# A change to a kernel

A Trainium2 kernel in raw Bass. Each change is traced through the code before it is run; then its result is given, and at the end why.

## The inputs

From the reference program:

~~~python
kernel_name = 'mk_seq_preln_d1_jaxref_r4_4f69de'
~~~

The reference program's inputs, by name, type and shape:

~~~text
L0_attn_x: float32 [16, 1024, 256]
L0_attn_Wq: float32 [256, 256]
L0_attn_Wk: float32 [256, 256]
L0_attn_Wv: float32 [256, 256]
L0_attn_Wo: float32 [256, 256]
L0_ffn_ln_g: float32 [256]
L0_ffn_ln_b: float32 [256]
L0_ffn_Wr: float32 [256, 7]
L0_ffn_W1: float32 [7, 256, 1024]
L0_ffn_W3: float32 [7, 256, 1024]
L0_ffn_W2: float32 [7, 1024, 256]
L0_ffn_W1s: float32 [256, 1024]
L0_ffn_W3s: float32 [256, 1024]
L0_ffn_W2s: float32 [1024, 256]
~~~

## The kernel

This version passes the check below. Parts that the changes do not touch are left out, as marked.

~~~python
import concourse.bass as bass
from concourse import mybir
from contextlib import ExitStack
F32, BF16, FP16, I32 = mybir.dt.float32, mybir.dt.bfloat16, mybir.dt.float16, mybir.dt.int32
ALU = mybir.AluOpType
ACT = mybir.ActivationFunctionType
AX = mybir.AxisListType
P = 128
D = 256
FT = D // P
# ... lines 11 to 16 stand in the diff
EPS = 1e-5
MASKED = -1e30
class Signal:
    def __init__(self, nc, name, per, unit=1, credit=1):
        self.sem = nc.alloc_semaphore(name)
        self.per, self.unit, self.credit = per, unit, credit
    def start(self, engine):
        if self.credit:
            engine.sem_inc(self.sem, self.credit * self.per * self.unit)
    def after(self, batch, events):
        if isinstance(batch, int):
            value = ((batch + self.credit) * self.per + events) * self.unit
            assert value > 0
            return value
        return batch * (self.per * self.unit) + (self.credit * self.per + events) * self.unit
# ... lines 32 to 34 left out
    def sb(name, shape, dt):
        return ctx.enter_context(nc.sbuf_tensor(name, shape, dt))
    def ps(name, shape, dt=F32):
        return ctx.enter_context(nc.psum_tensor(name, shape, dt))
    return sb, ps
# ... lines 40 to 47 stand in the diff
    ctx = ExitStack()
    with nc.cleanup_on_exit(), ctx:
        sb, ps = tensors(ctx, nc)
# ... lines 51 to 53 left out
            return s
        signals = []
# ... lines 56 to 62 stand in the diff
            .rearrange("p (f n o) -> p f n o", f=FT, n=4)
        whi = sb("whi", [P, FT, 4, D], FP16)
        wlo = sb("wlo", [P, FT, 4, D], FP16)
# ... lines 66 to 75 left out
        q_tok = sb("q_tok", [P, HEADS, PIECES, HD], FP16)
        k_tok = sb("k_tok", [P, HEADS, PIECES, HD], FP16)
        k_st = sb("k_st", [P, PAIRS, COLS], FP16)
        q_ev = sb("q_ev", [P, PAIRS, COLS], FP16)
        q_od = sb("q_od", [P, PAIRS, COLS], FP16)
        v_sb = sb("v_sb", [P, NB, HEADS, 2 * HD], F32)
# ... lines 82 to 91 stand in the diff
        pgv = sb("pgv", [P, HEADS, HD], F32)
        den = sb("den", [P, HEADS], F32)
        rec = sb("rec", [P, HEADS], F32)
        onum = sb("onum", [P, HEADS, HD], F32)
        o_tok = sb("o_tok", [P, HEADS, HD], F32)
        ot_hi = sb("ot_hi", [P, FT, P], FP16)
# ... lines 98 to 117 left out
        bank_v = ps("bank_v", [P, 512])
        bank_m = ps("bank_m", [P, 512])
# ... lines 120 to 122 left out
        qk_ps = bank_qk[:, :].rearrange("p (t h d) -> p t h d", t=2, h=HEADS)
        kst_ps = bank_qk[:, :].bitcast(FP16).rearrange("p (j t) -> p j t", j=PAIRS)
        gat_ps = bank_qk[:, :].rearrange("p (h d) -> p h d", h=HEADS)
        v_ps = bank_v[:, 0:D].rearrange("p (h d) -> p h d", h=HEADS)
# ... lines 127 to 133 stand in the diff
        w_lo_done = nc.alloc_semaphore("w_lo_done")
        setup = nc.alloc_semaphore("setup")
        passed = nc.alloc_semaphore("passed")
        zeroed = nc.alloc_semaphore("zeroed")
        fin = nc.alloc_semaphore("fin")
        fin_dma = nc.alloc_semaphore("fin_dma")
        x_loaded = [sig(f"x_loaded{s}", 1, 16) for s in range(NB)]
        res_loaded = [sig(f"res_loaded{s}", 2, 16) for s in range(4)]
# ... lines 142 to 154 stand in the diff
        maxed = sig("maxed", PAIRS * NB)
        weighed = sig("weighed", PAIRS * NB)
        exped = sig("exped", PAIRS * NB)
# ... lines 158 to 167 left out
        def place(b, s, lag):
            q = s - lag
            batch = b + q // NB
            if isinstance(b, int) and not 0 <= batch < batches:
# ... lines 172 to 178 stand in the diff
            with engine.Fori(1, batches - 1) as b:
                for s in range(NB):
# ... lines 181 to 184 left out
        def cols(s, extra=0):
            return slice(HALF_W + s * P - extra, HALF_W + (s + 1) * P + extra)
        block = ctx.enter_context(nc.Block())
        @block.sync
        def _(sp):
# ... lines 190 to 198 left out
            def slot(b, s):
# ... lines 200 to 203 left out
                if at := place(b, s, LAG["out"] - 2):
                    c, t = at
                    sp.wait_ge(y_ready.sem, y_ready.after(c, t - 3))
                    sp.sem_inc(passed, 1)
                    sp.dma_start(x_res[:, t % 4, :], x_v[c, t]).then_inc(res_loaded[t % 4].sem, 16)
                if at := place(b, s, LAG["out"]):
                    c, t = at
                    sp.wait_ge(y_ready.sem, y_ready.after(c, t + 1))
                    sp.sem_inc(passed, 1)
                    sp.dma_start(y_v[c, t], y_sb[:, t % 2, :]).then_inc(y_stored[t % 2].sem, 16)
                if s == 5 and (at := place(b, s, NB)):
# ... lines 215 to 221 stand in the diff
            sp.wait_ge(shared_loaded, 48)
# ... lines 223 to 231 left out
        def _(pool):
# ... lines 233 to 235 left out
            G = nc.gpsimd
# ... lines 237 to 243 stand in the diff
            G.memset(one_col[:, :], 1.0).then_inc(setup, 1)
            G.memset(mhalf[:, :], -0.5).then_inc(setup, 1)
            G.memset(v_sb[:, :, :, :], 1.0).then_inc(setup, 1)
            pool.wait_ge(zeroed, 7)
            def fill(out, op, value, base, mult, pattern):
                return G.affine_select(out=out, in_=out, compare_op=op, fill=value, base=base,
                                       channel_multiplier=mult, pattern=pattern)
# ... lines 251 to 265 stand in the diff
                if at := place(b, s, LAG["stats"]):
                    c, t = at
                    pool.wait_ge(stats_done.sem, stats_done.after(c, t + 1))
                    pool.sem_inc(passed, 1)
                    G.tensor_scalar(ve[:, t % 2:t % 2 + 1], mv[:, t % 2, 1:2], EPS, None, ALU.add)\
# ... lines 271 to 275 left out
                if at := place(b, s, LAG["gather"]):
                    c, t = at
                    pool.wait_ge(pg_done.sem, pg_done.after(c, t + 1))
                    pool.wait_ge(v0_copied.sem, v0_copied.after(c, 1))
                    pool.wait_ge(num_done.sem, num_done.after(c, t))
                    G.tensor_tensor(pgv[:, :, :], v0[:, :, :],
                                    pg[:, t, :].unsqueeze(2).to_broadcast([P, HEADS, HD]), ALU.mult)\
                        .then_inc(pgv_done.sem, 1)
                    pool.wait_ge(num_done.sem, num_done.after(c, t + 1))
# ... lines 285 to 288 left out
                if s == 4 and (at := place(b, s, s)):
                    c = at[0]
                    pool.wait_ge(v_copied.sem, v_copied.after(c, 2))
                    pool.wait_ge(o0_done.sem, o0_done.after(c, 0))
                    pool.sem_inc(passed, 1)
                    G.tensor_copy(v_keep[:, :, :, :], v_sb[:, 0:2, :, 0:HD]).then_inc(v_kept.sem, 1)
            turns(pool, slot)
        @block.vector
        def _(dve):
            V = nc.vector
# ... lines 299 to 306 stand in the diff
                dve.wait_ge(w_hi_done, n + 1)
                V.tensor_tensor(wlo[:, :, n, :], wstage[:, :, n, :], whi[:, :, n, :], ALU.subtract)\
                    .then_inc(w_lo_done, 1)
            dve.wait_ge(setup, 13)
            def slot(b, s):
                if at := place(b, s, LAG["maxima"]):
                    c, t = at
                    dve.wait_ge(g_done.sem, g_done.after(c, t + 1))
                    dve.wait_ge(maxed.sem, maxed.after(c, PAIRS * (t + 1)))
# ... lines 316 to 332 stand in the diff
                    dve.wait_ge(g_done.sem, g_done.after(c, 0))
                    V.tensor_copy(k0[:, :], k_st[:, :, HALF_W]).then_inc(k0_copied.sem, 1)
                    dve.wait_ge(qst_copied.sem, qst_copied.after(c, 2))
                    dve.wait_ge(s0_done.sem, s0_done.after(c, 0))
                    V.tensor_copy(z_st[0:64, 0:PAIRS * HEADS:HEADS + 2], q_ev[0:64, :, HALF_W])
                    V.tensor_copy(z_st[64:P, 1:PAIRS * HEADS:HEADS + 2], q_od[64:P, :, HALF_W])\
                        .then_inc(z_copied.sem, 1)
                def stats():
                    if at := place(b, s, LAG["stats"]):
# ... lines 342 to 345 left out
                        dve.sem_inc(passed, 1)
                        V.bn_aggr(mv[:, t % 2, :], st[:, t % 2, :]).then_inc(stats_done.sem, 1)
                def norm():
                    if at := place(b, s, LAG["norm"]):
                        c, t = at
                        dve.wait_ge(rstd_done.sem, rstd_done.after(c, t + 1))
                        dve.wait_ge(spread.sem, spread.after(c, t - 1))
                        V.tensor_scalar(xn[:, t % 2, :], x_in[:, t, :], mv[:, t % 2, 0:1], rs[:, t % 2:t % 2 + 1],
                                        ALU.subtract, ALU.mult).then_inc(normed.sem, 1)
                def maxima(p):
                    if at := place(b, s, LAG["scores"]):
                        c, t = at
                        n = PAIRS * t + p
                        dve.wait_ge(scored.sem, scored.after(c, n + 1))
                        if p == 0:
                            dve.wait_ge(mf_done.sem, mf_done.after(c, t))
                        V.tensor_reduce(mx[:, 2 * p:2 * p + 2],
                                        bank_s[p % 2][:, 0:2 * WIN].rearrange("p (h k) -> p h k", h=2),
                                        AX.X, ALU.max).then_inc(maxed.sem, 1)
                def split_qk():
# ... lines 366 to 381 stand in the diff
                        dve.wait_ge(kst_done.sem, kst_done.after(c, t + 1))
                        if t == 0:
                            dve.wait_ge(s0_done.sem, s0_done.after(c, 0))
                        V.tensor_copy(k_st[:, :, cols(t)], kst_ps).then_inc(kst_copied.sem, 1)
                def split_o():
                    if at := place(b, s, LAG["out"]):
                        c, t = at
                        dve.wait_ge(ot_hi_done.sem, ot_hi_done.after(c, t + 1))
                        V.tensor_tensor(ot_lo[:, :, :], tr_ps, ot_hi[:, :, :], ALU.subtract).then_inc(ot_split.sem, 1)
                def split_x():
                    if at := place(b, s, LAG["spread"]):
                        c, t = at
                        dve.wait_ge(xt_hi_done.sem, xt_hi_done.after(c, t + 1))
                        V.tensor_tensor(xt_lo[:, :, :], tr_ps, xt_hi[:, :, :], ALU.subtract).then_inc(xt_split.sem, 1)
                def add_o(half):
                    if at := place(b, s, LAG["weigh"]):
                        c, t = at
                        dve.wait_ge(valued.sem, valued.after(c, 2 * t + half + 1))
                        src = bank_o[:, :].rearrange("p (g w) -> p g w", g=2)
                        dst = o_acc[:, 2 * half:2 * half + 2, s_of(t):s_of(t) + 2 * HALF_W]
                        dve.wait_ge(o_copied.sem, o_copied.after(c, 2 * t + half - 1))
                        if t == 0:
                            dve.wait_ge(gat_done.sem, gat_done.after(c, 2 - NB))
                            V.tensor_copy(dst, src[:, :, 0:2 * HALF_W]).then_inc(added.sem, 1)
                        else:
                            V.tensor_tensor(dst, src[:, :, 0:2 * HALF_W], dst, ALU.add).then_inc(added.sem, 1)
                def sums():
                    if at := place(b, s, LAG["gather"]):
# ... lines 410 to 416 left out
                        dve.wait_ge(den_done.sem, den_done.after(c, t + 1))
                        V.reciprocal(rec[:, :], den[:, :]).then_inc(num_done.sem, 1)
                def residual():
                    if at := place(b, s, LAG["out"]):
                        c, t = at
                        dve.wait_ge(wo_done.sem, wo_done.after(c, t + 1))
                        dve.wait_ge(res_loaded[t % 4].sem, res_loaded[t % 4].after(c, t // 4 + 1))
                        dve.wait_ge(y_stored[t % 2].sem, y_stored[t % 2].after(c, t // 2))
                        V.tensor_tensor(y_sb[:, t % 2, :], wo_ps, x_res[:, t % 4, :], ALU.add)\
                            .then_inc(y_ready.sem, 1)
                def copy_v0():
                    if s == 7 and (at := place(b, s, 7)):
                        c = at[0]
                        dve.wait_ge(v0_done.sem, v0_done.after(c, 1))
                        dve.wait_ge(pgv_done.sem, pgv_done.after(c, 0))
                        V.tensor_copy(v0[:, :, :], bank_m[:, 0:D].rearrange("p (h d) -> p h d", h=HEADS))\
                            .then_inc(v0_copied.sem, 1)
# ... lines 434 to 455 stand in the diff
                    dve.wait_ge(s0_copied.sem, s0_copied.after(c, 2))
                    V.tensor_reduce(m0[:, :], s0[:, :], AX.X, ALU.max).then_inc(m0_done.sem, 1)
                    dve.wait_ge(m0_done.sem, m0_done.after(c, 1))
                    V.tensor_scalar(nb0[:, :], m0[:, :], -SCALE, None, ALU.mult).then_inc(nb0_done.sem, 1)
                if s == 1 and (at := place(b, s, NB)):
# ... lines 461 to 465 left out
                    V.scalar_tensor_tensor(out=o0_all[:, :], in0=bank_m[0:HEADS, 0:D], scalar=r0[:, 0:1],
                                           in1=own[:, :, :].rearrange("p h d -> p (h d)"),
                                           op0=ALU.mult, op1=ALU.mult).then_inc(o0_scaled.sem, 1)
# ... lines 469 to 472 left out
            V.tensor_tensor(ot_lo[:, :, 0:batches], tr_ps[:, :, 0:batches], ot_hi[:, :, 0:batches],
                            ALU.subtract).then_inc(fin, 1)
# ... lines 475 to 478 left out
        def _(act):
            A = nc.scalar
            for n in range(4):
                act.wait_ge(w_in, 64)
                A.activation(whi[:, :, n, :], wstage[:, :, n, :], ACT.Copy).then_inc(w_hi_done, 1)
            act.wait_ge(setup, 13)
            def slot(b, s):
                def exps(p):
                    if at := place(b, s, LAG["weigh"]):
                        c, t = at
                        n = PAIRS * t + p
                        act.wait_ge(weighed.sem, weighed.after(c, n + 1))
                        act.wait_ge(valued.sem, valued.after(c, 2 * t + (p // 4) - (1 if p % 4 < 4 else 0)))
                        A.activation(pt[:, p % 4, :, :], bank_w[p % 2][:, 0:2 * WIN]
                                     .rearrange("p (h k) -> p h k", h=2), ACT.Exp, scale=SCALE)\
                            .then_inc(exped.sem, 1)
                def qk_high():
                    if at := place(b, s, LAG["project"]):
                        c, t = at
                        act.wait_ge(qk_done.sem, qk_done.after(c, t + 1))
# ... lines 499 to 505 stand in the diff
                    if at := place(b, s, LAG["project"]):
                        c, t = at
                        act.wait_ge(v_done.sem, v_done.after(c, t + 1))
                        if t < 2:
                            act.wait_ge(v_kept.sem, v_kept.after(c, 0))
                        else:
                            act.wait_ge(o0_done.sem, o0_done.after(c, 0))
                        act.wait_ge(v0_done.sem, v0_done.after(c, 0))
                        A.activation(v_sb[:, t, :, 0:HD], v_ps, ACT.Copy).then_inc(v_copied.sem, 1)
                def copy_q():
                    if at := place(b, s, LAG["project"]):
                        c, t = at
                        act.wait_ge(qst_done.sem, qst_done.after(c, t + 1))
                        if t == 0:
                            act.wait_ge(z_copied.sem, z_copied.after(c, 0))
                        A.activation(q_ev[0:64, :, cols(t)], qst_ps[0:64], ACT.Copy).then_inc(qst_copied.sem, 1)
                        A.activation(q_od[64:P, :, cols(t)], qst_ps[64:P], ACT.Copy).then_inc(qst_copied.sem, 1)
                def o_high():
                    if at := place(b, s, LAG["out"]):
                        c, t = at
                        act.wait_ge(otr_done.sem, otr_done.after(c, t + 1))
                        act.wait_ge(wo_done.sem, wo_done.after(c, t))
                        A.activation(ot_hi[:, :, :], tr_ps, ACT.Copy).then_inc(ot_hi_done.sem, 1)
                def x_high():
                    if at := place(b, s, LAG["spread"]):
                        c, t = at
                        act.wait_ge(spread.sem, spread.after(c, t + 1))
                        act.wait_ge(v_done.sem, v_done.after(c, t))
                        A.activation(xt_hi[:, :, :], tr_ps, ACT.Copy).then_inc(xt_hi_done.sem, 1)
                def weight0():
                    if at := place(b, s, LAG["maxima"]):
# ... lines 537 to 543 stand in the diff
                        act.wait_ge(added.sem, added.after(c, 2 * t + half + 1))
                        src = bank_o[:, :].rearrange("p (g w) -> p g w", g=2)
                        act.wait_ge(gat_done.sem, gat_done.after(c, t + 2 - NB))
                        A.activation(o_acc[:, 2 * half:2 * half + 2, t * P + 2 * HALF_W:t * P + WIN],
                                     src[:, :, 2 * HALF_W:WIN], ACT.Copy).then_inc(o_copied.sem, 1)
                last = place(b, s, NB)
                if s == 0 and last:
                    c = last[0]
                    for half in range(2):
                        act.wait_ge(s0_done.sem, s0_done.after(c, half + 1))
# ... lines 554 to 573 stand in the diff
                    act.wait_ge(p0t_done.sem, p0t_done.after(c, 0))
                    act.wait_ge(r0_done.sem, r0_done.after(c, 0))
                    A.activation(p0[:, :], s0[:, :], ACT.Exp, bias=nb0[:, 0:1], scale=SCALE, accum_out=l0[:, 0:1])\
# ... lines 577 to 583 left out
                if s == 1 and last:
# ... lines 585 to 587 left out
                    A.activation(o0[:, :], bank_m[0:1, 0:D], ACT.Copy).then_inc(o0_copied.sem, 1)
            turns(act, slot)
            act.wait_ge(fin, 1)
            A.activation(ot_hi[:, :, 0:batches], tr_ps[:, :, 0:batches], ACT.Copy).then_inc(fin, 1)
        @block.tensor
        def _(pe):
            T = nc.tensor
            pe.wait_ge(w_lo_done, 4)
            pe.wait_ge(setup, 13)
# ... lines 597 to 603 left out
            def slot(b, s):
                last = place(b, s, NB)
                if s == 0 and last:
                    c = last[0]
# ... lines 608 to 614 stand in the diff
                            mm = T.matmul(bank_m[0:HEADS, :], z_st[:, j * HEADS:(j + 1) * HEADS],
                                          k_st[:, j, HALF_W + half * 512:HALF_W + (half + 1) * 512],
                                          start=j == 0, stop=j == PAIRS - 1)
                        mm.then_inc(s0_done.sem, 1)
                def project():
                    if at := place(b, s, LAG["project"]):
                        c, t = at
                        pe.wait_ge(xt_split.sem, xt_split.after(c, t + 1))
                        pe.wait_ge(num_done.sem, num_done.after(c, t - LAG["gather"]))
                        halves(bank_qk[:, :], xt_hi, xt_lo, slice(0, 2)).then_inc(qk_done.sem, 1)
                        if prev := place(b, s - 1, LAG["out"]):
                            pe.wait_ge(y_ready.sem, y_ready.after(prev[0], prev[1] + 1))
                        halves(bank_v[:, 0:D], xt_hi, xt_lo, 2).then_inc(v_done.sem, 1)
                def scores(p):
                    if at := place(b, s, LAG["scores"]):
                        c, t = at
                        n = PAIRS * t + p
                        bank = bank_s[p % 2]
                        variant = 1 if t == 0 else 2 if t == NB - 1 else 0
                        if p == 0:
                            pe.wait_ge(kst_copied.sem, kst_copied.after(c, min(t + 2, NB)))
                            pe.wait_ge(qst_copied.sem, qst_copied.after(c, 2 * (t + 1)))
                        pe.wait_ge(maxed.sem, maxed.after(c, n - 1))
                        for i, q in enumerate((q_ev, q_od)):
                            T.matmul(bank[:, i * WIN:(i + 1) * WIN], q[:, p, cols(t)],
                                     k_st[:, p, cols(t, HALF_W)], start=i == 0, stop=False,
                                     skip_group_check=True)
                        T.matmul(bank[:, 0:2 * WIN], idb[:, :],
                                 band[:, variant, :].unsqueeze(1).to_broadcast([P, 2, WIN]), start=False, stop=True,
                                 skip_group_check=True).then_inc(scored.sem, 1)
                def weigh(p):
                    if at := place(b, s, LAG["weigh"]):
                        c, t = at
# ... lines 648 to 663 stand in the diff
                def values(g):
                    if at := place(b, s, LAG["weigh"]):
                        c, t = at
                        if g == 0:
                            pe.wait_ge(v_copied.sem, v_copied.after(c, t + 1))
                        if g % 2 == 0:
                            pe.wait_ge(o_copied.sem, o_copied.after(c, 2 * t + g // 2))
                        pe.wait_ge(exped.sem, exped.after(c, PAIRS * t + 2 * g + 2))
                        for i in range(4):
                            h = 4 * g + i
                            mm = T.matmul(bank_o[32 * i:32 * i + 32, (g % 2) * 256:(g % 2) * 256 + WIN],
                                          v_sb[:, t, h, :], pt[:, (h // 2) % 4, h % 2, :], start=True, stop=True)
                        if g % 2:
                            mm.then_inc(valued.sem, 1)
                def rows_of_o():
                    if at := place(b, s, LAG["out"]):
# ... lines 680 to 686 stand in the diff
                            mm = T.transpose(tr_ps[:, f, :], o_tok[:, 8 * f:8 * f + 8, :].rearrange("p h d -> p (h d)"),
                                             id32[:, :])
                        mm.then_inc(otr_done.sem, 1)
# ... lines 690 to 701 stand in the diff
                        pe.wait_ge(qk_split.sem, qk_split.after(c, t + 1))
                        for j in range(PAIRS):
                            mm = T.transpose(kst_ps[:, j, :], k_tok[:, 2 * j:2 * j + 2].rearrange("p h r d -> p (h r d)"),
                                             id16[:, :])
                        mm.then_inc(kst_done.sem, 1)
                def stack_q():
                    if at := place(b, s, LAG["project"]):
                        c, t = at
                        pe.wait_ge(v_copied.sem, v_copied.after(c, t + 1))
                        for j in range(PAIRS):
                            mm = T.transpose(qst_ps[:, j, :], q_tok[:, 2 * j:2 * j + 2].rearrange("p h r d -> p (h r d)"),
                                             id16[:, :])
                        mm.then_inc(qst_done.sem, 1)
                def gather():
                    if at := place(b, s, LAG["gather"]):
                        c, t = at
                        pe.wait_ge(o_copied.sem, o_copied.after(c, 2 * min(t + 2, NB)))
                        if prev := place(b, s, LAG["project"]):
                            pe.wait_ge(kst_copied.sem, kst_copied.after(prev[0], prev[1] + 1))
                        for g in range(4):
                            mm = T.transpose(bank_qk[:, g * P:(g + 1) * P], o_acc[:, g, cols(t)], id32[:, :])
                        mm.then_inc(gat_done.sem, 1)
                def out():
                    if at := place(b, s, LAG["out"]):
                        c, t = at
                        pe.wait_ge(ot_split.sem, ot_split.after(c, t + 1))
                        if prev := place(b, s, LAG["project"]):
                            pe.wait_ge(qst_copied.sem, qst_copied.after(prev[0], 2 * (prev[1] + 1)))
                        halves(wo_ps, ot_hi, ot_lo, 3).then_inc(wo_done.sem, 1)
                def spread_x():
                    if at := place(b, s, LAG["spread"]):
# ... lines 733 to 739 stand in the diff
                            mm = T.transpose(tr_ps[:, f, :], xn[:, t % 2, f * P:(f + 1) * P], id32[:, :])
                        mm.then_inc(spread.sem, 1)
                def key0():
                    if at := place(b, s, LAG["scores"]):
                        c, t = at
                        pe.wait_ge(k0_copied.sem, k0_copied.after(c, 1))
                        if prev := place(b, s, LAG["spread"]):
                            pe.wait_ge(xt_split.sem, xt_split.after(prev[0], prev[1] + 1))
                        for j in range(PAIRS):
                            for i, q in enumerate((q_ev, q_od)):
                                mm = T.matmul(g_ps[:, 2 * j + i:2 * j + i + 1], q[:, j, cols(t)], k0[:, j:j + 1],
                                              start=True, stop=True)
                        mm.then_inc(g_done.sem, 1)
                def first_values():
# ... lines 754 to 784 stand in the diff
                    c = last[0]
                    pe.wait_ge(p0_done.sem, p0_done.after(c, 1))
                    if prev := place(b, s, LAG["spread"]):
                        pe.wait_ge(xt_split.sem, xt_split.after(prev[0], prev[1] + 1))
                    pe.sem_inc(passed, 1)
# ... lines 790 to 801 left out
                    pe.sem_inc(passed, 1)
# ... lines 803 to 838 left out
def shared_ffn(nc, W, persist, w_loaded, y, g, b_, wr, ew1, ew3, ew2, z, out, ew_loaded):
# ... lines 840 to 848 left out
    with nc.cleanup_on_exit(), ctx:
        sb, ps = tensors(ctx, nc)
# ... lines 851 to 880 left out
        setup = nc.alloc_semaphore("f_setup")
        passed = nc.alloc_semaphore("f_passed")
# ... lines 883 to 891 left out
        (up_a, up_b, gated, u_done, g_done, g_hi_done, g_split, down_done) = [sig("f_" + n, FC * NCH) for n in (
            "up_a", "up_b", "gated", "u_done", "g_done", "g_hi_done", "g_split", "down_done")]
        block = ctx.enter_context(nc.Block())
        def place(b, s, lag):
            q = s - lag
            batch = b + q // NCH
            if isinstance(b, int) and not 0 <= batch < batches:
                return None
            return batch, q % NCH
# ... lines 901 to 987 left out
        def _(dve):
# ... lines 989 to 1001 left out
            def slot(b, s):
                def stats():
# ... lines 1004 to 1014 left out
                def norm():
                    if at := place(b, s, -1):
                        c, t = at
                        dve.wait_ge(fac_done.sem, fac_done.after(c, t + 1))
                        dve.wait_ge(z_stored.sem, z_stored.after(c, t))
                        dve.wait_ge(turned.sem, turned.after(c, FT * t))
                        for j in range(CB):
                            i = V.tensor_scalar(z_sb[:, j], y_in[:, t, j], mv[:, j, 0:1], fac[:, j:j + 1],
                                                ALU.subtract, ALU.mult)
                        i.then_inc(z_ready.sem, 1)
# ... lines 1025 to 1065 left out
        def _(act):
            A = nc.scalar
# ... lines 1068 to 1072 left out
            def slot(b, s):
# ... lines 1074 to 1087 left out
                def affine():
                    if at := place(b, s, -1):
                        c, t = at
                        for i in range(FT):
                            act.wait_ge(turned.sem, turned.after(c, FT * t + i + 1))
                            act.wait_ge(h_done.sem, h_done.after(c, t))
                            A.activation(h32[:, i], bank_t[i][:, :], ACT.Identity, bias=bcol[:, i:i + 1],
                                         scale=gcol[:, i:i + 1]).then_inc(h32_done.sem, 1)
# ... lines 1096 to 1174 left out
def route(nc, logits, gather_rows, scatter_rows, batches):
    TT = logits.shape[1]
    BLOCKS = EXPERTS * SLOT_BLOCKS
    E = EXPERTS
    STEP = 32
    NSTEP = TOP * TT // STEP
    ctx = ExitStack()
    with nc.cleanup_on_exit(), ctx:
        sb, ps = tensors(ctx, nc)
# ... lines 1184 to 1237 left out
        def _(dve):
# ... lines 1239 to 1296 left out
            for m in range(NSTEP):
# ... lines 1298 to 1302 left out
                wide = [P, STEP, BLOCKS]
# ... lines 1304 to 1339 left out
def experts(nc, W, persist, ew1, ew3, ew2, gather_rows, scatter_rows, z, out):
# ... lines 1341 to 1348 left out
    with nc.cleanup_on_exit(), ctx:
        sb, ps = tensors(ctx, nc)
# ... lines 1351 to 1372 left out
        part = sb("e_part", [P, CB, E], F32)
# ... lines 1374 to 1383 left out
        setup = nc.alloc_semaphore("e_setup")
        passed = nc.alloc_semaphore("e_passed")
# ... lines 1386 to 1395 left out
        (up_a, up_b, gated, u_done, g_done, g_hi_done, g_split, down_done) = [sig("e_" + n, FC * NCH) for n in (
            "up_a", "up_b", "gated", "u_done", "g_done", "g_hi_done", "g_split", "down_done")]
# ... lines 1398 to 1400 left out
        def place(e, s, lag):
            q = s - lag
            at = e + q // NCH
            if isinstance(e, int) and not 0 <= at < E:
                return None
            return at, q % NCH
# ... lines 1407 to 1601 left out
        def _(act):
            A = nc.scalar
# ... lines 1604 to 1619 left out
            def slot(e, s):
# ... lines 1621 to 1643 left out
                def affine():
                    if at := place(e, s, -1):
                        c, t = at
                        for i in range(FT):
                            act.wait_ge(turned.sem, turned.after(c, FT * t + i + 1))
                            act.wait_ge(h_done.sem, h_done.after(c, t))
                            A.activation(h32[:, i], bank_t[i][:, 0:CT], ACT.Identity, bias=bcol[:, i:i + 1],
                                         scale=gcol[:, i:i + 1]).then_inc(h32_done.sem, 1)
# ... lines 1652 to 1748 left out
        sb, _ = tensors(ctx, nc)
# ... lines 1750 to 1779 left out
~~~

## The check

Each version is built for the chip and then run in the instruction-level simulator with its race detector on. The run must end, and the outputs must be finite and agree with the reference within bounds. A version can fail by a data race, a semaphore race, a deadlock, NaN or inf, wrong values, a read of memory that it has not written, or a refusal by the build. The simulator fills memory that was never written with NaN and refuses most reads of bytes that still belong to an earlier tile.

## Change 1, to the kernel above

~~~diff
--- before.py
+++ after.py
@@ -11,6 +11,8 @@
 HEADS, HD = 16, 16
 PAIRS = HEADS // 2
 PIECES = 4
+SHIFT_PART = 2
+SHIFT_UNIT = 1024.0
 HALF_W = 32
 WIN = P + 2 * HALF_W
 SCALE = HD ** -0.5
@@ -40,8 +42,8 @@
 def attention(nc, x, wq, wk, wv, wo, y, id32, W, shared, shared_loaded):
     batches, seq, _ = x.shape
     NB = seq // P
-    XLEAD = 4
-    LAG = dict(stats=-2, norm=-1, spread=-1, project=0, scores=2, maxima=3, weigh=5, gather=7, out=8)
+    XLEAD = 5
+    LAG = dict(stats=-3, norm=-2, spread=-1, project=0, scores=2, maxima=3, weigh=5, gather=7, out=8)
     x_v = x.rearrange("b (s p) d -> b s p d", p=P)
     y_v = y.rearrange("b (s p) d -> b s p d", p=P)
     COLS = seq + 2 * HALF_W
@@ -56,7 +58,6 @@
         id16 = sb("id16", [P, P], FP16)
         idb = sb("idb", [P, P], BF16)
         band = sb("band", [P, 3, WIN], BF16)
-        pick = sb("pick", [P, HEADS, P], BF16)
         first_row = sb("first_row", [P, P], F32)
         near0 = sb("near0", [P, 2], F32)
         wstage = W.up_hi[:, :, :, :].rearrange("p k f o -> p (k f o)").bitcast(F32)\
@@ -82,10 +83,9 @@
         k0 = sb("k0", [P, PAIRS], FP16)
         mx = sb("mx", [P, HEADS], F32)
         mf = sb("mf", [P, HEADS], F32)
-        ms = sb("ms", [P, 48], BF16)
+        ms = sb("ms", [P, 2, 64], FP16)
         eg = sb("eg", [P, HEADS], F32)
         pg = sb("pg", [P, NB, HEADS], F32)
-        ms_t = sb("ms_t", [P, COLS], BF16)
         pt = sb("pt", [P, 4, 2, WIN], F32)
         o_acc = sb("o_acc", [P, 4, COLS], F32)
         v0 = sb("v0", [P, HEADS, HD], F32)
@@ -127,7 +127,7 @@
         qst_ps = bank_v[:, :].bitcast(FP16).rearrange("p (j t) -> p j t", j=PAIRS)
         wo_ps = bank_v[:, 0:D]
         tr_ps = bank_m[:, 0:D].rearrange("p (f t) -> p f t", f=FT)
-        mst_ps = bank_m[:, :].bitcast(BF16)
+        mst_ps = bank_m[:, :].bitcast(FP16)
         g_ps = bank_m[:, 0:HEADS]
         w_in = nc.alloc_semaphore("w_in")
         w_hi_done = nc.alloc_semaphore("w_hi_done")
@@ -142,13 +142,13 @@
         y_stored = [sig(f"y_stored{s}", NB // 2, 16) for s in range(2)]
         o0_stored = sig("o0_stored", 1, 16)
         (stats_raw, stats_done, var_eps, rstd_done, normed, spread, xt_hi_done, xt_split, qk_done, v_done,
-         qk_hi, qk_split, v_copied, kst_done, qst_done, kst_copied, g_done, mf_done, ms_hi, ms_lo,
-         e_part, e_done, pg_done, mst_done, mst_copied, gat_done, den_done, rec_done, pgv_done,
+         qk_hi, qk_split, v_copied, kst_done, qst_done, kst_copied, g_done, mf_done, ms_done,
+         e_done, pg_done, mst_done, shift_ev, shift_od, gat_done, den_done, rec_done, pgv_done,
          num_done, o_done, otr_done, ot_hi_done, ot_split, wo_done, y_ready) = [sig(n) for n in (
              "stats_raw", "stats_done", "var_eps", "rstd_done", "normed", "spread", "xt_hi_done",
              "xt_split", "qk_done", "v_done", "qk_hi", "qk_split", "v_copied", "kst_done", "qst_done",
-             "kst_copied", "g_done", "mf_done", "ms_hi", "ms_lo", "e_part", "e_done", "pg_done",
-             "mst_done", "mst_copied", "gat_done", "den_done", "rec_done", "pgv_done", "num_done",
+             "kst_copied", "g_done", "mf_done", "ms_done", "e_done", "pg_done",
+             "mst_done", "shift_ev", "shift_od", "gat_done", "den_done", "rec_done", "pgv_done", "num_done",
              "o_done", "otr_done", "ot_hi_done", "ot_split", "wo_done", "y_ready")]
         qst_copied = sig("qst_copied", 2 * NB)
         scored = sig("scored", PAIRS * NB)
@@ -172,7 +172,7 @@
                 return None
             return batch, q % NB
         def turns(engine, body):
-            for s in range(-3, 0):
+            for s in range(LAG["stats"], 0):
                 body(0, s)
             for s in range(NB):
                 body(0, s)
@@ -215,7 +215,7 @@
                     c = at[0]
                     sp.wait_ge(o0_copied.sem, o0_copied.after(c, 1))
                     sp.dma_start(o0_dram[bass.ds(c, 1), :], o0[:, :]).then_inc(o0_stored.sem, 16)
-            for s in range(-XLEAD, -3):
+            for s in range(-XLEAD, LAG["stats"]):
                 slot(0, s)
             W.load(sp, *shared, shared_loaded)
             turns(sp, slot)
@@ -237,7 +237,7 @@
             G.memset(id32[:, :], 0.0).then_inc(zeroed, 1)
             G.memset(idb[:, :], 0.0).then_inc(zeroed, 1)
             G.memset(band[:, :, :], 0.0).then_inc(zeroed, 1)
-            G.memset(pick[:, :, :], 0.0).then_inc(zeroed, 1)
+            G.memset(k_tok[:, :, :, :], 0.0).then_inc(zeroed, 1)
             G.memset(first_row[:, :], 0.0).then_inc(zeroed, 1)
             G.memset(near0[:, :], 0.0).then_inc(zeroed, 1)
             G.memset(own[:, :, :], 0.0).then_inc(zeroed, 1)
@@ -251,15 +251,15 @@
             fill(id32[:, :], ALU.not_equal, 1.0, 0, 1, [[-1, P]]).then_inc(zeroed, 1)
             fill(idb[:, :], ALU.not_equal, 1.0, 0, 1, [[-1, P]]).then_inc(zeroed, 1)
             fill(band[:, :, :], ALU.is_ge, MASKED, 0, -1, [[0, 3], [1, WIN]]).then_inc(zeroed, 1)
-            fill(pick[:, :, :], ALU.not_equal, 1.0, 0, 1, [[-1, HEADS], [0, P]]).then_inc(zeroed, 1)
+            fill(k_tok[:, :, SHIFT_PART, :], ALU.not_equal, SHIFT_UNIT, 0, 0, [[1, HEADS], [-1, HD]])\
+                .then_inc(zeroed, 1)
             fill(first_row[:, :], ALU.not_equal, 1.0, 0, 1, [[0, P]]).then_inc(zeroed, 1)
             fill(near0[:, 1:2], ALU.is_gt, MASKED, -HALF_W, 1, [[0, 1]]).then_inc(zeroed, 1)
             fill(own[:, :, :], ALU.not_equal, 1.0, 0, 1, [[-1, HEADS], [0, HD]]).then_inc(zeroed, 1)
             pool.wait_ge(zeroed, 14)
             fill(band[:, :, :], ALU.is_ge, MASKED, 2 * HALF_W, 1, [[0, 3], [-1, WIN]]).then_inc(zeroed, 1)
-            fill(pick[:, :, :], ALU.not_equal, 1.0, -32, 1, [[-1, HEADS], [0, P]]).then_inc(zeroed, 1)
             G.tensor_copy(id16[:, :], id32[:, :]).then_inc(setup, 1)
-            pool.wait_ge(zeroed, 16)
+            pool.wait_ge(zeroed, 15)
             G.memset(band[:, 1, 0:HALF_W], MASKED).then_inc(setup, 1)
             G.memset(band[:, 2, HALF_W + P:WIN], MASKED).then_inc(setup, 1)
             def slot(b, s):
@@ -299,8 +299,8 @@
             V.memset(k_st[:, :, :].bitcast(I32), 0).then_inc(setup, 1)
             V.memset(q_ev[:, :, :].bitcast(I32), 0).then_inc(setup, 1)
             V.memset(q_od[:, :, :].bitcast(I32), 0).then_inc(setup, 1)
-            V.memset(ms_t[:, :], 0.0).then_inc(setup, 1)
-            V.memset(ms[:, :], 0.0).then_inc(setup, 1)
+            V.memset(q_tok[:, :, :, :], 0.0).then_inc(setup, 1)
+            V.memset(ms[:, :, :], 0.0).then_inc(setup, 1)
             V.memset(z_st[:, :], 0.0).then_inc(setup, 1)
             V.memset(o_acc[:, :, :], 0.0).then_inc(setup, 1)
             for n in range(4):
@@ -316,17 +316,12 @@
                     V.tensor_tensor(mf[:, :], g_ps, mx[:, :], ALU.max).then_inc(mf_done.sem, 1)
                     dve.wait_ge(mf_done.sem, mf_done.after(c, t + 1))
                     dve.wait_ge(mst_done.sem, mst_done.after(c, t))
-                    V.tensor_scalar(ms[:, 0:HEADS], mf[:, :], -1.0, None, ALU.mult).then_inc(ms_hi.sem, 1)
-                    dve.wait_ge(ms_hi.sem, ms_hi.after(c, t + 1))
-                    V.scalar_tensor_tensor(out=ms[:, 32:48], in0=mf[:, :], scalar=-1.0, in1=ms[:, 0:HEADS],
-                                           op0=ALU.mult, op1=ALU.subtract).then_inc(ms_lo.sem, 1)
+                    V.tensor_scalar(ms[:, :, 32:48], mf[:, :].unsqueeze(1).to_broadcast([P, 2, HEADS]),
+                                    -1.0 / SHIFT_UNIT, None, ALU.mult).then_inc(ms_done.sem, 1)
                     dve.wait_ge(pg_done.sem, pg_done.after(c, t))
-                    V.tensor_tensor(eg[:, :], g_ps, ms[:, 0:HEADS], ALU.add).then_inc(e_part.sem, 1)
-                    dve.wait_ge(e_part.sem, e_part.after(c, t + 1))
-                    dve.wait_ge(ms_lo.sem, ms_lo.after(c, t + 1))
-                    near = near0[:, 1:2] if t == 0 else near0[:, 0:1]
-                    V.scalar_tensor_tensor(out=eg[:, :], in0=eg[:, :], scalar=near, in1=ms[:, 32:48],
-                                           op0=ALU.add, op1=ALU.add).then_inc(e_done.sem, 1)
+                    dve.wait_ge(ms_done.sem, ms_done.after(c, t + 1))
+                    V.scalar_tensor_tensor(out=eg[:, :], in0=ms[:, 0, 32:48], scalar=SHIFT_UNIT, in1=g_ps,
+                                           op0=ALU.mult, op1=ALU.add).then_inc(e_done.sem, 1)
                 if s == 2 and (at := place(b, s, LAG["scores"])):
                     c = at[0]
                     dve.wait_ge(kst_copied.sem, kst_copied.after(c, 1))
@@ -366,16 +361,16 @@
                     if at := place(b, s, LAG["project"]):
                         c, t = at
                         dve.wait_ge(qk_hi.sem, qk_hi.after(c, t + 1))
-                        wide = [P, HEADS, 2, HD]
-                        V.tensor_tensor(q_tok[:, :, 1:4:2, :], qk_ps[:, 0].unsqueeze(2).to_broadcast(wide),
-                                        q_tok[:, :, 0:4:2, :], ALU.subtract)
-                        V.tensor_tensor(k_tok[:, :, 2:4, :], qk_ps[:, 1].unsqueeze(2).to_broadcast(wide),
-                                        k_tok[:, :, 0:2, :], ALU.subtract).then_inc(qk_split.sem, 1)
+                        V.tensor_tensor(k_tok[:, :, 3, :], qk_ps[:, 1], k_tok[:, :, 0, :], ALU.subtract)
+                        V.tensor_tensor(q_tok[:, :, 1, :], qk_ps[:, 0], q_tok[:, :, 0, :], ALU.subtract)\
+                            .then_inc(qk_split.sem, 1)
                 def shift_rows():
                     if at := place(b, s, LAG["maxima"]):
                         c, t = at
                         dve.wait_ge(mst_done.sem, mst_done.after(c, t + 1))
-                        V.tensor_copy(ms_t[0:48, cols(t)], mst_ps[0:48, 0:P]).then_inc(mst_copied.sem, 1)
+                        V.tensor_copy(q_ev[32:48, :, cols(t)],
+                                      mst_ps[32:48, 0:P].unsqueeze(1).to_broadcast([16, PAIRS, P]))\
+                            .then_inc(shift_ev.sem, 1)
                 def copy_k():
                     if at := place(b, s, LAG["project"]):
                         c, t = at
@@ -434,22 +429,22 @@
                 copy_v0()
                 maxima(0)
                 split_qk()
+                split_o()
                 maxima(1)
-                split_o()
                 maxima(2)
+                shift_rows()
                 copy_k()
-                shift_rows()
                 maxima(3)
                 stats()
+                split_x()
                 maxima(4)
+                maxima(5)
+                add_o(0)
                 sums()
-                add_o(0)
-                maxima(5)
+                norm()
                 residual()
-                norm()
                 maxima(6)
                 maxima(7)
-                split_x()
                 add_o(1)
                 if s == 0 and (at := place(b, s, NB)):
                     c = at[0]
@@ -499,7 +494,7 @@
                         wide = [P, HEADS, 2, HD]
                         act.wait_ge(qst_done.sem, qst_done.after(c, t))
                         act.wait_ge(kst_done.sem, kst_done.after(c, t))
-                        A.activation(q_tok[:, :, 0:4:2, :], qk_ps[:, 0].unsqueeze(2).to_broadcast(wide), ACT.Copy)
+                        A.activation(q_tok[:, :, 0:4:3, :], qk_ps[:, 0].unsqueeze(2).to_broadcast(wide), ACT.Copy)
                         A.activation(k_tok[:, :, 0:2, :], qk_ps[:, 1].unsqueeze(2).to_broadcast(wide), ACT.Copy)\
                             .then_inc(qk_hi.sem, 1)
                 def copy_v():
@@ -537,7 +532,15 @@
                         c, t = at
                         act.wait_ge(e_done.sem, e_done.after(c, t + 1))
                         act.wait_ge(num_done.sem, num_done.after(c, t + 1 - NB))
-                        A.activation(pg[:, t, :], eg[:, :], ACT.Exp, scale=SCALE).then_inc(pg_done.sem, 1)
+                        near = near0[:, 1:2] if t == 0 else near0[:, 0:1]
+                        A.activation(pg[:, t, :], eg[:, :], ACT.Exp, bias=near, scale=SCALE).then_inc(pg_done.sem, 1)
+                def shift_rows():
+                    if at := place(b, s, LAG["maxima"]):
+                        c, t = at
+                        act.wait_ge(mst_done.sem, mst_done.after(c, t + 1))
+                        A.activation(q_od[96:112, :, cols(t)],
+                                     mst_ps[96:112, 0:P].unsqueeze(1).to_broadcast([16, PAIRS, P]), ACT.Copy)\
+                            .then_inc(shift_od.sem, 1)
                 def copy_o(half):
                     if at := place(b, s, LAG["weigh"]):
                         c, t = at
@@ -554,20 +557,21 @@
                         A.activation(s0[:, half * 512:(half + 1) * 512], bank_m[0:HEADS, :], ACT.Copy)\
                             .then_inc(s0_copied.sem, 1)
                 weight0()
+                qk_high()
+                o_high()
                 exps(0)
-                qk_high()
+                copy_v()
                 exps(1)
-                o_high()
-                copy_v()
                 exps(2)
+                shift_rows()
                 exps(3)
+                x_high()
                 copy_q()
                 exps(4)
+                exps(5)
                 copy_o(0)
-                exps(5)
                 exps(6)
                 exps(7)
-                x_high()
                 if s == 0 and last:
                     c = last[0]
                     act.wait_ge(nb0_done.sem, nb0_done.after(c, 1))
@@ -608,7 +612,7 @@
                     pe.wait_ge(z_copied.sem, z_copied.after(c, 1))
                     pe.wait_ge(kst_copied.sem, kst_copied.after(c, NB))
                     prev = place(b, s, LAG["maxima"])
-                    pe.wait_ge(e_part.sem, e_part.after(prev[0], prev[1] + 1))
+                    pe.wait_ge(e_done.sem, e_done.after(prev[0], prev[1] + 1))
                     for half in range(2):
                         pe.wait_ge(s0_copied.sem, s0_copied.after(c, half))
                         for j in range(PAIRS):
@@ -648,16 +652,14 @@
                         n = PAIRS * t + p
                         bank = bank_w[p % 2]
                         if p == 0:
-                            pe.wait_ge(mst_copied.sem, mst_copied.after(c, min(t + 2, NB)))
+                            pe.wait_ge(shift_ev.sem, shift_ev.after(c, min(t + 2, NB)))
+                            pe.wait_ge(shift_od.sem, shift_od.after(c, min(t + 2, NB)))
                             pe.wait_ge(qst_copied.sem, qst_copied.after(c, 2 * min(t + 2, NB)))
                         pe.wait_ge(exped.sem, exped.after(c, n - 1))
                         for i, q in enumerate((q_ev, q_od)):
                             T.matmul(bank[:, i * WIN:(i + 1) * WIN], k_st[:, p, cols(t)],
                                      q[:, p, cols(t, HALF_W)], start=i == 0, stop=False,
                                      skip_group_check=True)
-                        for i in range(2):
-                            T.matmul(bank[:, i * WIN:(i + 1) * WIN], pick[:, 2 * p + i, :],
-                                     ms_t[:, cols(t, HALF_W)], start=False, stop=False, skip_group_check=True)
                         T.matmul(bank[:, 0:2 * WIN], idb[:, :],
                                  band[:, 0, :].unsqueeze(1).to_broadcast([P, 2, WIN]), start=False, stop=True,
                                  skip_group_check=True).then_inc(weighed.sem, 1)
@@ -680,7 +682,7 @@
                         c, t = at
                         pe.wait_ge(o_done.sem, o_done.after(c, t + 1))
                         if prev := place(b, s, LAG["maxima"]):
-                            pe.wait_ge(e_part.sem, e_part.after(prev[0], prev[1] + 1))
+                            pe.wait_ge(e_done.sem, e_done.after(prev[0], prev[1] + 1))
                         if s == 0:
                             pe.wait_ge(s0_copied.sem, s0_copied.after(c, 2))
                         for f in range(FT):
@@ -690,12 +692,11 @@
                 def shift_rows():
                     if at := place(b, s, LAG["maxima"]):
                         c, t = at
-                        pe.wait_ge(ms_lo.sem, ms_lo.after(c, t + 1))
-                        pe.wait_ge(e_part.sem, e_part.after(c, t + 1))
+                        pe.wait_ge(ms_done.sem, ms_done.after(c, t + 1))
+                        pe.wait_ge(e_done.sem, e_done.after(c, t + 1))
                         if prev := place(b, s, LAG["out"]):
                             pe.wait_ge(ot_split.sem, ot_split.after(prev[0], prev[1] + 1))
-                        pe.sem_inc(passed, 1)
-                        T.transpose(mst_ps[0:48, 0:P], ms[:, :], idb[:, :]).then_inc(mst_done.sem, 1)
+                        T.transpose(mst_ps[:, 0:P], ms[:, :, :].rearrange("p a c -> p (a c)"), id16[:, :]).then_inc(mst_done.sem, 1)
                 def stack_k():
                     if at := place(b, s, LAG["project"]):
                         c, t = at
@@ -733,7 +734,8 @@
                         c, t = at
                         pe.wait_ge(normed.sem, normed.after(c, t + 1))
                         if prev := place(b, s, LAG["maxima"]):
-                            pe.wait_ge(mst_copied.sem, mst_copied.after(prev[0], prev[1] + 1))
+                            pe.wait_ge(shift_ev.sem, shift_ev.after(prev[0], prev[1] + 1))
+                            pe.wait_ge(shift_od.sem, shift_od.after(prev[0], prev[1] + 1))
                         if prev := place(b, s, LAG["out"]):
                             pe.wait_ge(ot_split.sem, ot_split.after(prev[0], prev[1] + 1))
                         for f in range(FT):
@@ -754,31 +756,31 @@
                     if s == 7 and (at := place(b, s, 7)):
                         c = at[0]
                         if prev := place(b, s, LAG["maxima"]):
-                            pe.wait_ge(e_part.sem, e_part.after(prev[0], prev[1] + 1))
+                            pe.wait_ge(e_done.sem, e_done.after(prev[0], prev[1] + 1))
                         pe.wait_ge(v_copied.sem, v_copied.after(c, 1))
                         T.matmul(bank_m[:, 0:D], first_row[:, :], v_sb[:, 0, :, 0:HD], start=True, stop=True)\
                             .then_inc(v0_done.sem, 1)
                         pe.wait_ge(v0_copied.sem, v0_copied.after(c, 1))
                 first_values()
                 project()
+                rows_of_o()
                 scores(0), weigh(0)
-                rows_of_o()
                 scores(1), weigh(1)
-                stack_k()
                 shift_rows()
                 scores(2), weigh(2)
-                stack_q()
+                stack_k()
                 scores(3), weigh(3)
                 values(0)
+                spread_x()
+                stack_q()
+                scores(4), weigh(4)
+                values(1)
+                scores(5), weigh(5)
                 gather()
-                scores(4), weigh(4)
                 out()
-                scores(5), weigh(5)
-                values(1)
                 scores(6), weigh(6)
                 scores(7), weigh(7)
                 values(2)
-                spread_x()
                 if not (s == 1 and last):
                     key0()
                 if s == 1 and last:
~~~

### Trace

1. Hunks in order.
- Constants `SHIFT_PART = 2`, `SHIFT_UNIT = 1024.0`.
- `XLEAD` 5; `stats` -3, `norm` -2; prologue ranges follow `LAG["stats"]`.
- `pick`, `ms_t` removed; `ms` becomes `[P, 2, 64]` FP16; `mst_ps` FP16 view of `bank_m`.
- Signals `ms_hi`, `ms_lo`, `e_part`, `mst_copied` give way to `ms_done`, `shift_ev`, `shift_od`.
- Pool: memset and fill of `k_tok` piece 2; `zeroed` 16 becomes 15.
- DVE: memset `q_tok`; one-piece `ms`; `eg` in one op; `split_qk` writes k piece 3, q piece 1; `shift_rows` writes `q_ev[32:48]`; new order.
- ACT: q pieces 0 and 3; `near` as bias; new `shift_rows` from `bank_m` into `q_od[96:112]`; new order.
- PE: waits renamed; `pick` matmuls gone; full-width `mst_ps` transpose; new order.

2. Setup counts. Pool posts 7 memsets, 7 fills (14), then one fill: 15, matching `wait_ge(zeroed, 15)`. `setup`: 3 Pool memsets, `id16`, 2 `band` memsets, 7 DVE memsets = 13, matching `wait_ge(setup, 13)`. The `k_tok` fill completes before `id16` (`zeroed` 14), so `setup` 13 covers it before ACT writes other pieces.

3. Prologue. NB is 8 (two halves of 512 keys). `turns` starts at -3 as before; SP runs -5, -4 first. The `x_in` load and the waits inside `stats` are in lines 200 to 203 and 342 to 345, left out.

4. Earlier stats and norm. In DVE slot s, `stats` handles t = s+3, `norm` handles s+2. `mv[:, t % 2]` for s+3 was last read by `norm(s+1)` in slot s-1; `norm(s+2)` reads the other parity. `norm(t)` waits `spread.after(c, t - 1)`, meaning `spread(t-2)` finished with `xn[:, t % 2]`. For c=0, t=0 the value is 8-1 = 7, positive and met by the credit.

5. Piece algebra. k pieces are (hi, hi, shift, lo), q pieces (hi, lo, shift, hi): hi·hi + hi·lo + lo·hi plus the shift row. The fill pattern `h - d == 0` puts 1024 at (h, 2, d=h). After the transpose, rows 32:48 (even head) and 96:112 (odd head) hold piece 2. `ms` columns 32:48 and 96:112 carry -m/1024, transposed onto those partitions, so head h picks -m_h. `eg` uses the same rounded `ms`, so the rounding cancels between `pt` and `pg`. `near` of -1e30 as bias still gives exp 0. `k0` and `z_st` copy column `HALF_W` in slot 2, before the shift of block 0 in slot 3, and `copy_q` rewrites rows 32:48 with zeros from `q_tok` piece 2.

6. Operand legality. The `eg` op has one PSUM tensor, `g_ps`. The FP16 transpose writes 128 unit-step elements from offset 0, an aligned even run. Partition starts 32 and 96 are quadrant starts, equal for input and output.

7. Do DVE and ACT collide on `bank_m`? Both `shift_rows` wait only `mst_done.after(c, t + 1)`, so they can run together. DVE reads partitions 32:48 (quadrant 1), ACT reads 96:112 (quadrant 3). The Trainium skill, "PSUM — Partial Sum Buffer", states that two engines on different quadrants of one bank ran clean when measured, and that only the same bank and quadrant collides. These are separate quadrants, both reads. The next writer, `spread_x`, waits on both `shift_ev` and `shift_od`.

8. Shift write against readers of `q_ev` `cols(t)`. The write in slot t+3 follows `mst_done(t)`. PE issues `scores(0)`, `scores(1)` of block t+1 before that transpose and `scores(2..7)` after; their q operand is `cols(t+1)`, disjoint. `scores(t)` and `key0(t)` ran in slot t+2, and `ms_done` follows `maxed` and `g_done` for t. In the same slot `weigh` handles block t-2 and reads `cols(t-2, HALF_W)`, reaching 32 columns into block t-1, never block t. `weigh(t)` waits shifts up to `min(t + 2, NB)`: t=0 needs blocks 0, 1 (slots 3, 4) in slot 5; t=7 needs 8. Write after `copy_q(t)`: `scores(t)` waited `qst_copied`, chained through `mst_done`.

9. `copy_q(c, t)` overwrites rows that old weighs read. The last reader of block t of batch c-1 is `weigh(t+1)`, at slot t+6-8 = t-2. `copy_q` waits `qst_done(t)`, a later PE instruction; the skill's TensorE page, "TensorE: Matmul & The Clock Gate", says matmuls end in program order. Old shift writes are covered by that weigh's wait. For t=7, `weigh(0)` of the same batch reads only to block 1.

10. `bank_m` chain in the new PE order: `rows_of_o` waits `e_done`; `shift_rows` waits `e_done`, `ot_split`; `spread_x` waits both shifts; `key0` waits `xt_split`. For s=0, score matmuls wait `e_done`. When `rows_of_o` lacks a maxima `prev` at the tail, earlier `e_done` waits on PE already passed. `pe.sem_inc(passed, 1)` goes from `shift_rows`; no printed line waits on `passed`, and the three waits before the transpose stay.

11. `bank_qk` and `bank_v`. `stack_k` waits `qk_split`, `gather` waits `kst_copied`; `stack_q` waits `v_copied`, `out` waits `qst_copied`. `qk_split` rides on the second DVE op, after the `k_tok` op on an in-order queue; the old code likewise covered `q_tok`, and here `stack_q` follows `stack_k`, which holds the `qk_split` wait. `split_qk` reads `bank_qk` after `qk_hi`.

12. Deadlock walk, steady slot.
- PE `project` feeds ACT `qk_high`; `rows_of_o` feeds `o_high`, then DVE `split_o`, which sits after `maxima(0)`; `scores(0)` needs only `rows_of_o` issued.
- ACT `weight0` needs `e_done`, at the top of DVE's slot, which waits `g_done` from last slot's `key0`.
- PE `shift_rows` needs `split_o`, ahead of `maxima(1)`. DVE `maxima(2)` needs `scores(2)`, waiting `maxima(0)`. `weigh(2)` needs `exps(0)`.
- DVE `copy_k` needs `stack_k`, before `scores(3)`. `values(0)` needs `exps(1)`.
- `spread_x` needs DVE and ACT shifts; ACT's comes after `exps(2)`, needing `weigh(2)`, already issued. `normed` comes from the previous slot.
- ACT `x_high`, DVE `split_x`, then `copy_q` after `stack_q`. `scores(4)` needs `maxima(2)`, `weigh(4)` `exps(2)`, `values(1)` `exps(3)`, `weigh(5)` `exps(3)`.
- `gather(t)` needs `o_copied` through block t+1, weighed in slot s-1. `out` needs `copy_q`, already reachable.
- `add_o(0)` needs `values(1)`; `sums` needs `gather`; `residual` needs `out`; `scores(6)` needs `maxima(4)`, ahead of all three. `values(2)` needs `copy_o(0)` and `exps(5)`, both reachable.
No cycle appears.

13. Accuracy. Dropping lo·lo costs about 2^-22 relative. An FP16 `ms` is good to 2^-11 relative, or 6e-5 absolute when subnormal, and cancels by step 5.

14. No certain fault shows. The riskiest new accesses are the parallel DVE and ACT reads of `bank_m`, kept apart by quadrant and closed for the next writer by `pe.wait_ge(shift_od.sem, ...)` in `spread_x`; a bank-level conflict there is the possible failure. A pass is forecast.

Verdict before the run: it passes the check (chance of passing: 62 in 100).

### Result

The version failed with a data race.

~~~text
PsumBankConflict: PSUM bank conflict (core 0): PE WRITE(bank_v) and the earlier Activation READ(bank_v) both use PSUM bank 1, partitions 0-31, and nothing orders them: the earlier instruction is Activation instruction #10 and engine PE is only synchronized with Activation instructions through #9.
Prior Instruction I-2799 : ACT Activation wait:S[z_copied]>=1 out=[dt.float16@q_ev_set+32:[[8704, 64], [1088, 8], [1, 128]]] in=[dt.float16@bank_v_set:[[1024, 64], [1, 1024]], 0, 1, 0] func=ActivationFunctionType.Copy  update:S[qst_copied]++1
Current Instruction I-4405 :  PE Matmult out=[dt.float32@bank_v_set:[[512, 128], [1, 256]]] in=[dt.float16@whi_set+512:[[2048, 128], [1, 256]], dt.float16@xt_hi_set:[[256, 128], [1, 128]]] start_tensor_calc=True stop_tensor_calc=False tile_size=(128, 128) tile_position=(0, 0) 
~~~

## Trying a fix

PE's write of `bank_v` is the first V matmul of `project`. The earlier read is the first ACT `copy_q` activation, Activation #10; PE is synchronized only through #9. In the first slots of batch 0, `out` has no block, so its `qst_copied` wait is skipped; the `y_ready` wait is absent too. Before the change ACT ran `x_high` after `copy_q`, so `xt_split`, awaited by the next `project`, also covered `copy_q`. Moving `x_high` ahead of `copy_q` removed that cover. A repair must make V projection t wait for both copies of each earlier block, `2 * t` events. Placed at the write, the wait serves every slot and keeps the new order. For `bank_qk`, DVE still runs `copy_k` before `split_x`, so no matching wait is missing there.

~~~diff
--- before.py
+++ after.py
@@ -629,4 +629,5 @@
                         if prev := place(b, s - 1, LAG["out"]):
                             pe.wait_ge(y_ready.sem, y_ready.after(prev[0], prev[1] + 1))
+                        pe.wait_ge(qst_copied.sem, qst_copied.after(c, 2 * t))
                         halves(bank_v[:, 0:D], xt_hi, xt_lo, 2).then_inc(v_done.sem, 1)
                 def scores(p):
~~~

The wait puts both `copy_q` reads before the next V matmul, whether or not `out` runs. It closes no cycle: the needed `copy_q` belongs to the previous slot, and its `stack_q` and preceding exponentials are fed by PE instructions already issued. Beyond the starting credit, all `qst_copied` increments come from ACT in order, so the count is safe. Later moved orders, tail slots and left-out lines may still hide another fault, but the printed `bank_m` and `bank_qk` chains hold. A pass is likelier than not. Chance of passing: 77 in 100.

The patched version passed the check.

The run confirms that the missing order between `copy_q` and the next V matmul was the only fault that the check met. The added wait cures it and keeps every line of the change. It gives up only the unsafe overlap, and where `out` has run in the previous slot it orders nothing new. Where `gather` has not run, the `bank_qk` order still rests on `copy_k` preceding `split_x`. The patched version was not run on a chip.

## Why change 1 failed

The deciding rule comes from the message and from the Trainium skill, "PSUM — Partial Sum Buffer": accesses by two engines to one bank and quadrant must be ordered. In the passing kernel, in the slots before `out` first runs, the `xt_split` wait gave this order, and only through ACT's queue, with no wait that named the copy.

A chip is exposed too: an overlap raises `PSUM_COLLISION` with wrong reads, and a late copy would read V values as q.

The trace in hindsight. Step 11 went wrong: "`stack_q` waits `v_copied`, `out` waits `qst_copied`". It treated `out` as the next writer of `bank_v` after `copy_q`, which holds only once `out` runs. With `LAG["out"]` at 8, slot 0 of batch 0 has no `out`, and the next writer is `project` in slot 1, which the step never listed.

Step 12 wrote down the new order, "ACT `x_high`, DVE `split_x`, then `copy_q`", but tested it only for deadlock in a steady slot. Comparing with the old ACT list, where `x_high()` followed `exps(7)`, and running slots 0 and 1 by hand would have shown the lost ordering.

Step 14 therefore closed too early with "No certain fault shows". The risk it named, the two `shift_rows` reads of `bank_m`, is not what the message reports, and the patched version passed with those reads unchanged.

To carry over. When a change reorders calls within an engine's slot, list for each PSUM bank and each SBUF buffer that the moved calls touch every reader and its next writer, and check whether the order came only through a later instruction on the reader's queue. Run the first slots by hand, where waits under `if prev := place(...)` are absent.
